# A change to a kernel

A Trainium2 kernel in Tile for eight cores. Each change is traced through the code before it is run; then its result is given, and at the end why.

## The inputs

From the reference program:

~~~python
kernel_name = 'mk_hybrid_d1_jaxref_r8_a6402f'
~~~

The reference program's inputs, by name, type and shape, before any split over the cores:

~~~text
L0_attn_a_x: bfloat16 [16, 512, 128]
L0_attn_a_w_in: bfloat16 [384, 128]
L0_attn_a_b_in: bfloat16 [384]
L0_attn_a_w_out: bfloat16 [128, 128]
L0_attn_a_b_out: bfloat16 [128]
L0_attn_b_Wqkv: bfloat16 [384, 128]
L0_attn_b_Wo: bfloat16 [128, 128]
L0_attn_b_log_xi: bfloat16 [16]
L0_attn_b_pi_gate_logit: bfloat16 [16]
L0_attn_b_e_gate_logit: bfloat16 [16]
L0_ffn_gate_w: bfloat16 [16, 128]
L0_ffn_Wg: bfloat16 [16, 256, 128]
L0_ffn_Wu: bfloat16 [16, 256, 128]
L0_ffn_Wd: bfloat16 [16, 128, 256]
L0_ffn_Ws_g: bfloat16 [256, 128]
L0_ffn_Ws_u: bfloat16 [256, 128]
L0_ffn_Ws_d: bfloat16 [128, 256]
~~~

## The kernel

This version passes the check below. Parts that the changes do not touch are left out, as marked.

~~~python
import math
import numpy as np
import concourse.bass as bass
import concourse.tile as tile
from concourse import mybir
F32 = mybir.dt.float32
BF = mybir.dt.bfloat16
HF = mybir.dt.float16
I32 = mybir.dt.int32
AF = mybir.ActivationFunctionType
OP = mybir.AluOpType
AX = mybir.AxisListType
NB = 2
H = 16
RS8 = 1.0 / math.sqrt(8.0)
NEG = -30000.0
BOUND = 60.0
MAGIC = 12582912.0
def input_shard_spec():
    return {"L0_attn_a_x": (("core_a", "core_b", "hbm"), None, None)}
def _consts():
    p = np.arange(128)
    ident = np.eye(128, dtype=np.float32)
    tri = (p[:, None] <= p[None, :]).astype(np.float32)
    ones = np.ones((128, 128), np.float32)
# ... lines 26 to 29 left out
    iota1 = np.broadcast_to((np.arange(64) + 1.0)[None, :], (128, 64))
# ... lines 31 to 40 left out
def kernel(tc, ins, outs):
    nc = tc.nc
    V, A, G, T, S = nc.vector, nc.scalar, nc.gpsimd, nc.tensor, nc.sync
# ... lines 44 to 49 left out
    with es:
        cp = es.enter_context(tc.tile_pool(name="cp", bufs=1))
        wp = es.enter_context(tc.tile_pool(name="wp", bufs=2))
        pp = es.enter_context(tc.tile_pool(name="pp", bufs=2, space=bass.MemoryType.PSUM))
        def PW(name="W"):
            return pp.tile([128, 512], F32, name="pw", tag="W", bufs=3)
        def PWB():
            return pp.tile([128, 1024], HF, name="pwb", tag="W", bufs=3)
        def PS2():
            return pp.tile([128, 2, 512], F32, name="ps2", tag="S", bufs=2)
        PX = ins["L0_attn_a_x"]
        xs_all = cp.tile([128, NB, 128], BF, name="xs")
        S.dma_start(out=xs_all[:], in_=PX[:, :, :].rearrange("b (p r) d -> p b r d", r=4)[:, :, 0, :])
        xs = [xs_all[:, b:b + 1, :] for b in range(NB)]
        cf = cp.tile([128, cf_np.shape[1]], F32, name="cf")
        S.dma_start(out=cf[:], in_=cf_d[:, :])
        winT = cp.tile([128, 1, 384], BF, name="winT")
        S.dma_start_transpose(out=winT[:], in_=ins["L0_attn_a_w_in"][:, :])
        binb = cp.tile([128, 384], BF, name="binb")
        S.dma_start(out=binb[:], in_=ins["L0_attn_a_b_in"][:].unsqueeze(0).to_broadcast([128, 384]))
        cb = cp.tile([128, cb_np.shape[1]], HF, name="cb")
        S.dma_start(out=cb[:], in_=cb_d[:, :])
        gv = cp.tile([128, 3, 16], BF, name="gv")
        for i, nm in enumerate(["L0_attn_b_pi_gate_logit", "L0_attn_b_e_gate_logit", "L0_attn_b_log_xi"]):
            S.dma_start(out=gv[:, i, :], in_=ins[nm][:].unsqueeze(0).to_broadcast([128, 16]))
        woaT = cp.tile([128, 1, 128], BF, name="woaT")
        S.dma_start_transpose(out=woaT[:], in_=ins["L0_attn_a_w_out"][:, :])
        bout = cp.tile([1, 128], BF, name="bout")
        S.dma_start(out=bout[:], in_=ins["L0_attn_a_b_out"][:].unsqueeze(0))
        xb_all = cp.tile([128, NB, 4, 128], BF, name="xb")
        S.dma_start(out=xb_all[:], in_=PX[:, :, :].rearrange("b (j p) d -> p b j d", p=128))
        xb = [xb_all[:, b] for b in range(NB)]
        gwT = cp.tile([128, 1, 16], BF, name="gwT")
        S.dma_start_transpose(out=gwT[:], in_=ins["L0_ffn_gate_w"][:, :])
        wqkvT = cp.tile([128, 1, 384], BF, name="wqkvT")
        S.dma_start_transpose(out=wqkvT[:], in_=ins["L0_attn_b_Wqkv"][:, :])
        wobT = cp.tile([128, 1, 128], BF, name="wobT")
        S.dma_start_transpose(out=wobT[:], in_=ins["L0_attn_b_Wo"][:, :])
        wsg = cp.tile([128, 1, 256], BF, name="wsg")
        S.dma_start_transpose(out=wsg[:], in_=ins["L0_ffn_Ws_g"][:, :])
        wsu = cp.tile([128, 1, 256], BF, name="wsu")
        S.dma_start_transpose(out=wsu[:], in_=ins["L0_ffn_Ws_u"][:, :])
        wsd = cp.tile([128, 2, 128], BF, name="wsd")
        S.dma_start_transpose(out=wsd[:], in_=ins["L0_ffn_Ws_d"][:, :])
        wgT = cp.tile([128, 1, 4096], BF, name="wgT")
        S.dma_start_transpose(out=wgT[:], in_=ins["L0_ffn_Wg"][:, :, :].rearrange("e f d -> (e f) d"))
        wuT = cp.tile([128, 1, 4096], BF, name="wuT")
        S.dma_start_transpose(out=wuT[:], in_=ins["L0_ffn_Wu"][:, :, :].rearrange("e f d -> (e f) d"))
        wdT = cp.tile([128, 2, 2048], BF, name="wdT")
        S.dma_start_transpose(out=wdT[:], in_=ins["L0_ffn_Wd"][:, :, :].rearrange("e d f -> (e d) f"))
        o = 0
        def take(w):
            nonlocal o
            r = cb[:, o:o + w]
            o += w
            return r
        ident = take(128)
        tri = take(128)
        ones = take(128)
# ... lines 109 to 112 left out
        iota1 = take(64).rearrange("p (s t) -> p s t", t=2).unsqueeze(1).to_broadcast([128, 16, 32, 2])
        ind = take(512)
        identf = cf[:, 0:128]
# ... lines 116 to 119 left out
        zeros = cp.tile([1, 288], HF, name="zeros")
        G.memset(zeros[:], 0.0)
        QK, VA = [], []
        for b in range(NB):
            t = cp.tile([128, 4, 2, 16, 32], HF, name=f"QK{b}")
            V.memset(t[:].rearrange("p j c h r -> p (j c h r)"), 0.0)
            QK.append(t)
            v = cp.tile([128, 4, 16, 9], HF, name=f"VA{b}")
            G.memset(v[:], 1.0)
            VA.append(v)
        gw32 = cp.tile([128, 16], F32, name="gw32")
        G.tensor_copy(gw32[:], gwT[:, 0, :])
        win32 = cp.tile([128, 384], F32, name="win32")
        G.tensor_copy(win32[:], winT[:, 0, :])
        woa32 = cp.tile([128, 128], F32, name="woa32")
        G.tensor_copy(woa32[:], woaT[:, 0, :])
        def layernorm(x, nb, outb, out32=None):
            st = wp.tile([128, 4, 6], F32, name="st")
            mv = wp.tile([128, 4, 2], F32, name="mv")
            for j in range(nb):
                V.bn_stats(st[:, j, :], x[:, j, :])
            for j in range(nb):
                V.bn_aggr(mv[:, j, :], st[:, j, :])
            ve = wp.tile([128, 4], F32, name="ve")
            V.tensor_scalar(ve[:, 0:nb], mv[:, 0:nb, 1], 1e-5, None, op0=OP.add)
            rs = wp.tile([128, 4], F32, name="rs")
            G.tensor_tensor(rs[:, 0:nb], ve[:, 0:nb], mhalf[:, 0:nb], op=OP.pow)
            for j in range(nb):
                dst = out32 if out32 is not None else outb
                V.tensor_scalar(dst[:, j, :], x[:, j, :], mv[:, j, 0:1], rs[:, j:j + 1],
                                op0=OP.subtract, op1=OP.mult)
            if out32 is not None and outb is not None:
                G.tensor_copy(outb[:, 0:nb, :], out32[:, 0:nb, :])
        def attn_a(b):
            xn = wp.tile([128, 1, 128], F32, name="xna")
# ... lines 155 to 158 left out
            xnT = wp.tile([128, 128], F32, name="xnaT")
# ... lines 160 to 163 left out
            qkv = wp.tile([128, 48, 8], F32, name="qkva")
            V.tensor_tensor(qkv[:].rearrange("p h d -> p (h d)"), pq[:, 0:384], binb[:], op=OP.add)
            qk = wp.tile([128, 32, 32], HF, name="qka")
# ... lines 167 to 173 left out
            va = wp.tile([128, 16, 17], HF, name="vaa")
# ... lines 175 to 181 left out
            qkT = wp.tile([128, 8, 128], HF, name="qkaT")
            V.tensor_copy(qkT[:], ptq[:].rearrange("p (a b) -> p a b", b=128))
            def QT(h, sg_):
                return qkT[32 * (h % 4):32 * (h % 4) + 24, h // 4, 64 * sg_:64 * sg_ + 64]
            def KT(h, sg_):
                return qkT[32 * (h % 4):32 * (h % 4) + 24, 4 + h // 4, 64 * sg_:64 * sg_ + 64]
            mx = wp.tile([128, 4, 4], F32, name="mxa")
# ... lines 189 to 207 left out
            qT2 = wp.tile([128, 4, 128], HF, name="qaT2")
            V.tensor_copy(qT2[:], ptq2[:, 0:512].rearrange("p (a b) -> p a b", b=128))
            pT = wp.tile([128, 4, 4, 64], HF, name="pTa")
# ... lines 211 to 233 left out
            rc = wp.tile([128, 16], F32, name="rca")
            V.reciprocal(rc[:], pov[:, :, 16])
            ol = wp.tile([128, 16, 8], F32, name="ola")
            V.tensor_copy(ol[:], pov[:, :, 8:16])
            on = wp.tile([128, 16, 8], F32, name="ona")
# ... lines 239 to 243 left out
            oT = wp.tile([128, 128, 4], F32, name="oTa")
# ... lines 245 to 252 left out
            y = wp.tile([128, 4, 128], F32, name="x1", tag=f"x1_{b}", bufs=1)
            V.tensor_tensor(y[:], pr[:].rearrange("p (j d) -> p j d", d=128), xb[b], op=OP.add)
            x1[b] = y
        def ffn(b, x, li, y=None):
            h32 = wp.tile([128, 4, 128], F32, name="h32", bufs=1)
            hb = wp.tile([128, 4, 128], HF, name="hb")
            layernorm(x, 4, hb, h32)
            if li == 1:
                x16 = wp.tile([128, 4, 128], HF, name="x16")
                G.tensor_copy(x16[:], x[:])
            pt = PW()
            for j in range(4):
                T.transpose(pt[:, 128 * j:128 * j + 128], h32[:, j, :], identf)
            hT32 = wp.tile([128, 512], F32, name="hT32", bufs=1)
            A.copy(hT32[:], pt[:])
            hT = wp.tile([128, 512], HF, name="hT")
            V.tensor_copy(hT[:], pt[:])
            yield
            pl = PW()
            lg = pl[:, 0:64].rearrange("p (j e) -> p j e", e=16)
            for j in range(4):
                T.matmul(lg[:, j, :], hT32[:, 128 * j:128 * j + 128], gw32[:], start=True, stop=True)
            mx = wp.tile([128, 4], F32, name="mxg")
            V.tensor_reduce(out=mx[:], in_=lg, axis=AX.X, op=OP.max)
            lm = wp.tile([128, 4, 16], F32, name="lm")
            V.tensor_tensor(lm[:], lg, mx[:].unsqueeze(2).to_broadcast([128, 4, 16]), op=OP.subtract)
            ex = wp.tile([128, 4, 16], F32, name="ex")
            A.activation(out=ex[:], in_=lm[:], func=AF.Exp)
            sm = wp.tile([128, 4], F32, name="smg")
            V.tensor_reduce(out=sm[:], in_=ex[:], axis=AX.X, op=OP.add)
            rc = wp.tile([128, 4], F32, name="rcg")
            V.reciprocal(rc[:], sm[:])
            sc = wp.tile([128, 2, 2, 16], F32, name="sc")
            V.tensor_tensor(sc[:].rearrange("p b a e -> p a b e"), ex[:].rearrange("p (a b) e -> p a b e", b=2),
                            rc[:].rearrange("p (a b) -> p a b", b=2).unsqueeze(3).to_broadcast([128, 2, 2, 16]),
                            op=OP.mult)
            scb = wp.tile([128, 2, 2, 16], HF, name="scb")
# ... lines 290 to 292 left out
            for par in range(2):
                T.transpose(ps[0:32, 128 * par:128 * par + 128], sc[:, par].rearrange("p a e -> p (a e)"), identf)
            scT = wp.tile([32, 256], F32, name="scT")
            V.tensor_copy(scT[:], ps[0:32, 0:256])
            top = wp.tile([32, 64], F32, name="top")
            wk = wp.tile([32, 256], F32, name="wk")
            cur = scT
            for r in range(8):
                yield
# ... lines 302 to 305 left out
            yield
            tsw = wp.tile([32, 64], F32, name="tsw")
            V.stream_shuffle(tsw[:], top[:], [(i + 16) % 32 for i in range(32)])
            tm = wp.tile([32, 64], F32, name="tm")
            V.tensor_tensor(tm[:], top[:], tsw[:, ::-1], op=OP.max)
            thr = wp.tile([32, 1], F32, name="thr")
            V.tensor_reduce(out=thr[:], in_=tm[:], axis=AX.X, op=OP.min)
            msk = wp.tile([32, 256], HF, name="msk")
# ... lines 314 to 316 left out
            for par in range(2):
                T.transpose(pm[:, 32 * par:32 * par + 32], msk[:, 128 * par:128 * par + 128], ident[0:32, 0:32])
            mt = wp.tile([128, 2, 2, 16], HF, name="mt")
            V.tensor_copy(mt[:].rearrange("p a b e -> p b a e"),
                          pm[:, 0:64].rearrange("p (b a e) -> p b a e", b=2, a=2))
            mtv = mt[:].rearrange("p a b e -> p (a b) e")
            pc = PW()
            pos = pc[:, 0:64].rearrange("p (j e) -> p j e", e=16)
            for i in range(3):
                T.matmul(pos[:, i + 1:4, :], ones, mtv[:, i:i + 1, :].to_broadcast([128, 3 - i, 16]),
                         start=(i == 0), stop=False, skip_group_check=True)
            T.matmul(pc[:, 0:64], tri, mt[:].rearrange("p a b e -> p (a b e)"), start=False, stop=True,
                     skip_group_check=True)
            yield
            pmk = wp.tile([128, 4, 16, 2], HF, name="pmk")
            V.tensor_tensor(pmk[:], pos.unsqueeze(3).to_broadcast([128, 4, 16, 2]),
                            mtv.unsqueeze(3).to_broadcast([128, 4, 16, 2]), op=OP.mult)
            sel = wp.tile([128, 4, 16, 64], HF, name="sel")
            for j in range(4):
                yield
                V.tensor_tensor(sel[:, j].rearrange("p e (s t) -> p e s t", t=2), iota1,
                                pmk[:, j].unsqueeze(2).to_broadcast([128, 16, 32, 2]), op=OP.is_equal)
            self_ = sel[:].rearrange("p j e s -> p j (e s)")
            xg = wp.tile([128, 16, 64], HF, name="xg")
            for n in range(2):
                yield
                pg = PW()
                for j in range(4):
                    T.matmul(pg[:], hb[:, j, :], self_[:, j, 512 * n:512 * n + 512], start=(j == 0), stop=(j == 3))
                dst = xg[:, 8 * n:8 * n + 8, :].rearrange("p e s -> p (e s)")
                src = pg[:]
                if n == 0:
                    V.tensor_copy(dst, src)
                else:
                    A.copy(dst, src)
            yield
            pwt = PW()
            wv = pwt[:, 0:16].rearrange("p (q e) -> p q e", e=2)
            for q in range(8):
                for j in range(4):
                    T.matmul(wv[:, q, :], self_[:, j, 128 * q:128 * q + 128],
                             scb[:, j % 2, j // 2, 2 * q:2 * q + 2], start=(j == 0), stop=(j == 3), skip_group_check=True)
            wsl = wp.tile([128, 8], F32, name="wsl")
            V.tensor_copy(wsl[0:64, :], wv[0:64, :, 0])
            V.tensor_copy(wsl[64:128, :], wv[64:128, :, 1])
            selT = wp.tile([128, 8, 512], HF, name="selT")
            for q2 in range(4):
                yield
                ptb = PWB()
                for qq in range(2):
                    q = 2 * q2 + qq
                    for j in range(4):
                        T.transpose(ptb[:, 512 * qq + 128 * j:512 * qq + 128 * j + 128],
                                    self_[:, j, 128 * q:128 * q + 128], ident)
                dst = selT[:, 2 * q2:2 * q2 + 2, :].rearrange("p a t -> p (a t)")
                if q2 % 2 == 0:
                    V.tensor_copy(dst, ptb[:])
                else:
                    A.copy(dst, ptb[:])
            yield "front"
            hs = wp.tile([128, 2, 512], HF, name="hs")
            gl = wp.tile([128, 512], HF, name="gls")
            for f in range(2):
                yield
                gu = PS2()
                T.matmul(gu[:, 0, :], wsg[:, 0, 128 * f:128 * f + 128], hT[:], start=True, stop=True)
                T.matmul(gu[:, 1, :], wsu[:, 0, 128 * f:128 * f + 128], hT[:], start=True, stop=True)
                gl = wp.tile([128, 512], HF, name="gls")
                A.activation(out=gl[:], in_=gu[:, 0, :], func=AF.Gelu)
                V.tensor_tensor(hs[:, f, :], gl[:], gu[:, 1, :], op=OP.mult)
            eo = wp.tile([128, 8, 128], HF, name="eo")
            for e4 in range(4):
# ... lines 389 to 400 left out
                gl = wp.tile([128, 512], HF, name="gle")
                A.activation(out=gl[:], in_=gu[:, 0, :], func=AF.Gelu)
                he = wp.tile([128, 4, 2, 64], HF, name="he")
# ... lines 404 to 429 left out
            if li == 0:
                y = wp.tile([128, 4, 128], F32, name="xf", tag=f"xf{li}_{b}", bufs=1)
# ... lines 432 to 437 left out
        def make_qT(b):
            qT = []
            for g in range(4):
                ptb = PWB()
                for c in range(2):
                    for j in range(4):
                        T.transpose(ptb[:, 512 * c + 128 * j:512 * c + 128 * j + 128],
                                    QK[b][:, j, c, 4 * g:4 * g + 4, :], ident)
                t = wp.tile([128, 2, 512], HF, name="qkT", tag=f"qkT{g}")
                V.tensor_copy(t[:].rearrange("p c t -> p (c t)"), ptb[:])
                qT.append(t)
            return qT
        def attn_b(b, x):
            xn = wp.tile([128, 4, 128], HF, name="xnb", tag="hb")
# ... lines 452 to 456 left out
            xnT = wp.tile([128, 512], HF, name="xnbT")
            V.tensor_copy(xnT[:], pt[:, 0:512])
            qk, va = QK[b], VA[b]
            n2 = wp.tile([128, 4, 2, 16], F32, name="n2", bufs=1)
            tcv = tcos[:].rearrange("p (j g) -> p j g", j=4)
            tsv = tsin[:].rearrange("p (j g) t -> p j g t", j=4)
            for j in range(4):
# ... lines 464 to 466 left out
                sq = wp.tile([128, 32, 8], F32, name="sq")
                A.activation(out=sq[:].rearrange("p h d -> p (h d)"), in_=pq[:, 0:256], func=AF.Square)
                V.tensor_reduce(out=n2[:, j].rearrange("p c h -> p (c h)"), in_=sq[:], axis=AX.X, op=OP.add)
                t1 = wp.tile([128, 2, 64, 2], F32, name="t1")
                t2 = wp.tile([128, 2, 64, 2], F32, name="t2")
# ... lines 472 to 480 left out
            n1 = wp.tile([128, 16], F32, name="n1")
# ... lines 482 to 484 left out
            km = wp.tile([16, 1], F32, name="km")
            V.tensor_reduce(out=km[:], in_=pn[0:16, 0:128], axis=AX.X, op=OP.max)
            dg = wp.tile([16, 16], F32, name="dg")
# ... lines 488 to 490 left out
            qk2 = wp.tile([128, 4, 16], F32, name="qk2")
# ... lines 492 to 496 left out
            qT = make_qT(b)
            yield "qT"
            on = wp.tile([128, 4, 16, 8], HF, name="onb")
            rmin = wp.tile([128, 2], F32, name="rmin")
            for hf in range(2):
                po = pp.tile([128, 4, 8, 9], F32, name="po", tag="O", bufs=1)
                T.matmul(po[:], zeros[0:1, 0:128], zeros[0:1, 0:288], start=True, stop=False, skip_group_check=True)
                for hp in range(4):
                    for kbs in ((0,), (1,), (2, 3)):
# ... lines 506 to 512 left out
                        for kb in kbs:
# ... lines 514 to 518 left out
                            for i in range(2):
                                h = 8 * hf + 2 * hp + i
                                r0 = 32 * (h % 4)
                                t = qT[h // 4]
                                T.matmul(ps[:, i, c0:c0 + w], t[r0:r0 + 32, 1, 128 * kb:128 * kb + 128],
                                         t[r0:r0 + 32, 0, 128 * kb:512], start=False, stop=True,
                                         skip_group_check=True)
                        pT = wp.tile([128, 2, 512], BF, name="pTb", bufs=3)
# ... lines 527 to 535 left out
                rc = wp.tile([128, 4, 8], F32, name="rcb")
# ... lines 537 to 542 left out
            x3[b] = out_b(b, x, on)
        def out_b(b, x, on):
            ptb = PWB()
            for j in range(4):
                T.transpose(ptb[:, 128 * j:128 * j + 128], on[:, j].rearrange("p h d -> p (h d)"), ident)
            oT = wp.tile([128, 512], HF, name="oTb")
            V.tensor_copy(oT[:], ptb[:, 0:512])
            pr = PW()
            for j in range(4):
                js = slice(128 * j, 128 * j + 128)
                T.matmul(pr[:, js], oT[:, js], wobT[:, 0, :], start=True, stop=True)
            x3 = wp.tile([128, 4, 128], F32, name="x3", tag=f"x1_{b}", bufs=1)
            V.tensor_tensor(x3[:], pr[:].rearrange("p (j d) -> p j d", d=128), x[:], op=OP.add)
            return x3
        def attn_b_slow(b, x):
            qT = make_qT(b)
            va = VA[b]
            on = wp.tile([128, 4, 16, 8], HF, name="onb")
            for h in range(H):
                r0 = 32 * (h % 4)
                t = qT[h // 4]
                for qb in range(4):
                    nk = 128 * (qb + 1)
                    ps = PW()
                    T.matmul(ps[:, nk - 128:nk], ident, mk_qk, start=True, stop=False, skip_group_check=True)
                    T.matmul(ps[:, 0:nk], t[r0:r0 + 12, 0, 128 * qb:128 * qb + 128], t[r0:r0 + 12, 1, 0:nk],
                             start=False, stop=True, skip_group_check=True)
                    mx = wp.tile([128, 1], F32, name="mxs")
                    V.tensor_reduce(out=mx[:], in_=ps[:, 0:nk], axis=AX.X, op=OP.max)
                    nm = wp.tile([128, 1], F32, name="nms")
                    V.tensor_scalar(nm[:], mx[:], -RS8, None, op0=OP.mult)
                    pe_ = wp.tile([128, 512], HF, name="pes", bufs=1)
                    A.activation(out=pe_[:, 0:nk], in_=ps[:, 0:nk], func=AF.Exp, scale=RS8, bias=nm[:])
                    ptb = PWB()
                    for kb in range(qb + 1):
                        T.transpose(ptb[:, 128 * kb:128 * kb + 128], pe_[:, 128 * kb:128 * kb + 128], ident)
                    pts = wp.tile([128, 512], HF, name="pts", bufs=1)
                    V.tensor_copy(pts[:, 0:nk], ptb[:, 0:nk])
                    po = PW()
                    for kb in range(qb + 1):
                        T.matmul(po[:, 0:9], pts[:, 128 * kb:128 * kb + 128], va[:, kb, h, :],
                                 start=(kb == 0), stop=(kb == qb))
                    rc = wp.tile([128, 1], F32, name="rcs")
                    V.reciprocal(rc[:], po[:, 8:9])
                    V.tensor_scalar(on[:, qb, h, :], po[:, 0:8], rc[:], None, op0=OP.mult)
            return out_b(b, x, on)
        def part(g, mark=None):
            for m in g:
                if mark is not None and m == mark:
                    return
                yield
        def drive(*ps):
            live = [[g, 0, n] for g, n in ps]
            while live:
                q = min(live, key=lambda t: t[1] / t[2])
                try:
                    next(q[0])
                    q[1] += 1
                except StopIteration:
                    live.remove(q)
        x1, x2, x3, x4 = [None] * 2, [None] * 2, [None] * 2, [None] * 2
        drive((attn_a(0), 10), (attn_a(1), 10))
        ge = cp.tile([128, 3, 16], F32, name="ge")
        A.activation(out=ge[:], in_=gv[:], func=AF.Exp, scale=-1.0)
        sg = cp.tile([128, 2, 16], F32, name="sg")
        V.tensor_scalar(sg[:], ge[:, 0:2, :], 1.0, None, op0=OP.add)
        sgr = cp.tile([128, 2, 16], F32, name="sgr")
        V.reciprocal(sgr[:], sg[:])
        cdec = cp.tile([128, 16], F32, name="cdec")
        V.tensor_tensor(cdec[:], sgr[:, 1, :], ge[:, 2, :], op=OP.mult)
        V.tensor_scalar(cdec[:], cdec[:], math.sqrt(8.0), None, op0=OP.mult)
        chi = cp.tile([128, 16], HF, name="chi")
        V.tensor_copy(chi[:], cdec[:])
        clo = cp.tile([128, 16], HF, name="clo")
        V.tensor_tensor(clo[:], cdec[:], chi[:], op=OP.subtract)
        th = cp.tile([128, 4, 16, 4], F32, name="th")
# ... lines 619 to 622 left out
        nn = cp.tile([128, 256], F32, name="nn")
        V.tensor_scalar(nn[:], thf, 1.0 / (2 * math.pi), MAGIC, op0=OP.mult, op1=OP.add)
        V.tensor_scalar(nn[:], nn[:], MAGIC, None, op0=OP.subtract)
        rr = cp.tile([128, 256], F32, name="rr")
# ... lines 627 to 629 left out
        ra = cp.tile([128, 256], F32, name="ra")
        V.scalar_tensor_tensor(ra[:], rr[:], -1.0, rr[:], op0=OP.mult, op1=OP.min)
        V.tensor_scalar(ra[:], ra[:], math.pi / 2, None, op0=OP.add)
        tcos = cp.tile([128, 256], F32, name="tcos")
        A.activation(out=tcos[:], in_=ra[:], func=AF.Sin)
        tsin = cp.tile([128, 256, 2], F32, name="tsin")
        A.activation(out=tsin[:, :, 1], in_=rr[:], func=AF.Sin)
        V.tensor_scalar(tsin[:, :, 0], tsin[:, :, 1], -1.0, None, op0=OP.mult)
        def aug(b):
            t = QK[b]
            for r, src in ((8, chi), (9, clo)):
                G.tensor_copy(t[:, :, 0, :, r], src[:].unsqueeze(1).to_broadcast([128, 4, 16]))
                G.tensor_scalar(t[:, :, 1, :, r + 2], src[:].unsqueeze(1).to_broadcast([128, 4, 16]), -1.0, None,
                                op0=OP.mult)
                G.tensor_copy(t[:, :, 0, :, r + 2], posc.unsqueeze(2).to_broadcast([128, 4, 16]))
                G.tensor_copy(t[:, :, 1, :, r], posc.unsqueeze(2).to_broadcast([128, 4, 16]))
            G.memset(t[:, :, 1, :, 12], 1.0)
        for b in range(NB):
            aug(b)
        bad = cp.tile([128, 4], F32, name="bad")
        for b in range(NB):
            x4[b] = cp.tile([128, 4, 128], BF, name=f"x4_{b}")
        f0, f1 = ffn(0, x1[0], 0), ffn(1, x1[1], 0)
        drive((part(f0, "front"), 24))
        drive((f0, 7), (part(f1, "front"), 20))
        b0 = attn_b(0, x2[0])
        drive((f1, 8), (part(b0, "qT"), 8))
        b1 = attn_b(1, x2[1])
        drive((b0, 25), (part(b1, "qT"), 25))
        g0 = ffn(0, x3[0], 1, x4[0])
        drive((b1, 25), (part(g0, "front"), 24))
        g1 = ffn(1, x3[1], 1, x4[1])
        drive((g0, 7), (part(g1, "front"), 20))
        drive((g1, 7))
        pb = PW()
        T.matmul(pb[0:1, 0:4], onesf[:, 0:1], bad[:], start=True, stop=True)
        fl = wp.tile([1, 1], F32, name="fl")
        V.tensor_reduce(out=fl[:], in_=pb[0:1, 0:4], axis=AX.X, op=OP.add)
        fi = wp.tile([1, 1], I32, name="fi")
        V.tensor_copy(fi[:], fl[:])
        nbad = nc.values_load(fi[0:1, 0:1], engines=(mybir.EngineType.Activation, mybir.EngineType.PE,
                                                     mybir.EngineType.DVE, mybir.EngineType.Pool),
                              min_val=0, max_val=512)
        with tc.If(nbad > 0):
            for b in range(NB):
                drive((ffn(b, attn_b_slow(b, x2[b]), 1, x4[b]), 1))
        ov = out[:, :, :].rearrange("(r b) (p j) d -> b p r (j d)", b=2, j=4)
        for b in range(NB):
# ... lines 678 to 685 left out
~~~

## The check

Each version is built for the chip and then run in the instruction-level simulator with its race detector on. The run must end, and the outputs must be finite and agree with the reference within bounds. A version can fail by a data race, a semaphore race, a deadlock, NaN or inf, wrong values, a read of memory that it has not written, or a refusal by the build. The simulator fills memory that was never written with NaN and refuses most reads of bytes that still belong to an earlier tile. Tile gives a tile its slot at its first write; tiles of one tag take their slots in the order in which the code first writes them, while other ready work may be reordered; a deadlock over slots is found when the kernel is built.

## Change 1, to the kernel above

~~~diff
--- before.py
+++ after.py
@@ -133,7 +133,7 @@
         G.tensor_copy(win32[:], winT[:, 0, :])
         woa32 = cp.tile([128, 128], F32, name="woa32")
         G.tensor_copy(woa32[:], woaT[:, 0, :])
-        def layernorm(x, nb, outb, out32=None):
+        def layernorm(x, nb, outb, out32=None, act=()):
             st = wp.tile([128, 4, 6], F32, name="st")
             mv = wp.tile([128, 4, 2], F32, name="mv")
             for j in range(nb):
@@ -144,10 +144,17 @@
             V.tensor_scalar(ve[:, 0:nb], mv[:, 0:nb, 1], 1e-5, None, op0=OP.add)
             rs = wp.tile([128, 4], F32, name="rs")
             G.tensor_tensor(rs[:, 0:nb], ve[:, 0:nb], mhalf[:, 0:nb], op=OP.pow)
+            dst = out32 if out32 is not None else outb
+            if act:
+                nm = wp.tile([128, 4], F32, name="lnm")
+                V.scalar_tensor_tensor(nm[:, 0:nb], mv[:, 0:nb, 0], -1.0, rs[:, 0:nb], op0=OP.mult, op1=OP.mult)
             for j in range(nb):
-                dst = out32 if out32 is not None else outb
-                V.tensor_scalar(dst[:, j, :], x[:, j, :], mv[:, j, 0:1], rs[:, j:j + 1],
-                                op0=OP.subtract, op1=OP.mult)
+                if j in act:
+                    A.activation(out=dst[:, j, :], in_=x[:, j, :], func=AF.Identity, scale=rs[:, j:j + 1],
+                                 bias=nm[:, j:j + 1])
+                else:
+                    V.tensor_scalar(dst[:, j, :], x[:, j, :], mv[:, j, 0:1], rs[:, j:j + 1],
+                                    op0=OP.subtract, op1=OP.mult)
             if out32 is not None and outb is not None:
                 G.tensor_copy(outb[:, 0:nb, :], out32[:, 0:nb, :])
         def attn_a(b):
@@ -253,137 +260,149 @@
             y = wp.tile([128, 4, 128], F32, name="x1", tag=f"x1_{b}", bufs=1)
             V.tensor_tensor(y[:], pr[:].rearrange("p (j d) -> p j d", d=128), xb[b], op=OP.add)
             x1[b] = y
-        def ffn(b, x, li, y=None):
-            h32 = wp.tile([128, 4, 128], F32, name="h32", bufs=1)
-            hb = wp.tile([128, 4, 128], HF, name="hb")
-            layernorm(x, 4, hb, h32)
-            if li == 1:
-                x16 = wp.tile([128, 4, 128], HF, name="x16")
-                G.tensor_copy(x16[:], x[:])
-            pt = PW()
-            for j in range(4):
-                T.transpose(pt[:, 128 * j:128 * j + 128], h32[:, j, :], identf)
-            hT32 = wp.tile([128, 512], F32, name="hT32", bufs=1)
-            A.copy(hT32[:], pt[:])
-            hT = wp.tile([128, 512], HF, name="hT")
-            V.tensor_copy(hT[:], pt[:])
-            yield
+        def ffn(xin, li, ys=None):
+            hT, hb, x16, hs, xg, wsl, selT, sel, eo = [{} for _ in range(9)]
             pl = PW()
-            lg = pl[:, 0:64].rearrange("p (j e) -> p j e", e=16)
-            for j in range(4):
-                T.matmul(lg[:, j, :], hT32[:, 128 * j:128 * j + 128], gw32[:], start=True, stop=True)
-            mx = wp.tile([128, 4], F32, name="mxg")
+            lgv = pl[:, 0:128].rearrange("p (b j e) -> p b j e", b=2, e=16)
+            for b in range(NB):
+                x = xin[b]
+                h32 = wp.tile([128, 4, 128], F32, name="h32", bufs=2)
+                hb[b] = wp.tile([128, 4, 128], HF, name="hb")
+                layernorm(x, 4, hb[b], h32, act=(2, 3))
+                if li == 1:
+                    x16[b] = wp.tile([128, 4, 128], HF, name="x16")
+                    G.tensor_copy(x16[b][:], x[:])
+                yield
+                pt = PW()
+                for j in range(4):
+                    T.transpose(pt[:, 128 * j:128 * j + 128], h32[:, j, :], identf)
+                hT32 = wp.tile([128, 512], F32, name="hT32", bufs=1)
+                A.copy(hT32[:], pt[:])
+                hT[b] = wp.tile([128, 512], HF, name="hT")
+                V.tensor_copy(hT[b][:], pt[:])
+                yield
+                for j in range(4):
+                    T.matmul(lgv[:, b, j, :], hT32[:, 128 * j:128 * j + 128], gw32[:], start=True, stop=True,
+                             skip_group_check=True)
+            lg = pl[:, 0:128].rearrange("p (j e) -> p j e", e=16)
+            mx = wp.tile([128, 8], F32, name="mxg")
             V.tensor_reduce(out=mx[:], in_=lg, axis=AX.X, op=OP.max)
-            lm = wp.tile([128, 4, 16], F32, name="lm")
-            V.tensor_tensor(lm[:], lg, mx[:].unsqueeze(2).to_broadcast([128, 4, 16]), op=OP.subtract)
-            ex = wp.tile([128, 4, 16], F32, name="ex")
+            lm = wp.tile([128, 8, 16], F32, name="lm", bufs=1)
+            V.tensor_tensor(lm[:], lg, mx[:].unsqueeze(2).to_broadcast([128, 8, 16]), op=OP.subtract)
+            ex = wp.tile([128, 8, 16], F32, name="ex", bufs=1)
             A.activation(out=ex[:], in_=lm[:], func=AF.Exp)
-            sm = wp.tile([128, 4], F32, name="smg")
+            sm = wp.tile([128, 8], F32, name="smg")
             V.tensor_reduce(out=sm[:], in_=ex[:], axis=AX.X, op=OP.add)
-            rc = wp.tile([128, 4], F32, name="rcg")
+            rc = wp.tile([128, 8], F32, name="rcg")
             V.reciprocal(rc[:], sm[:])
-            sc = wp.tile([128, 2, 2, 16], F32, name="sc")
-            V.tensor_tensor(sc[:].rearrange("p b a e -> p a b e"), ex[:].rearrange("p (a b) e -> p a b e", b=2),
-                            rc[:].rearrange("p (a b) -> p a b", b=2).unsqueeze(3).to_broadcast([128, 2, 2, 16]),
+            sc = wp.tile([128, 2, 4, 16], F32, name="sc", bufs=1)
+            V.tensor_tensor(sc[:], ex[:].rearrange("p (q r) e -> p r q e", r=2),
+                            rc[:].rearrange("p (q r) -> p r q", r=2).unsqueeze(3).to_broadcast([128, 2, 4, 16]),
                             op=OP.mult)
-            scb = wp.tile([128, 2, 2, 16], HF, name="scb")
+            scb = wp.tile([128, 2, 4, 16], HF, name="scb", bufs=1)
             G.tensor_copy(scb[:], sc[:])
             yield
             ps = PW()
             for par in range(2):
-                T.transpose(ps[0:32, 128 * par:128 * par + 128], sc[:, par].rearrange("p a e -> p (a e)"), identf)
-            scT = wp.tile([32, 256], F32, name="scT")
-            V.tensor_copy(scT[:], ps[0:32, 0:256])
-            top = wp.tile([32, 64], F32, name="top")
-            wk = wp.tile([32, 256], F32, name="wk")
+                T.transpose(ps[0:64, 128 * par:128 * par + 128], sc[:, par].rearrange("p a e -> p (a e)"), identf)
+            scT = wp.tile([64, 256], F32, name="scT", bufs=1)
+            V.tensor_copy(scT[:], ps[0:64, 0:256])
+            top = wp.tile([64, 64], F32, name="top", bufs=1)
+            wk = wp.tile([64, 256], F32, name="wk", bufs=1)
+            def shared(b, f):
+                gu = PS2()
+                T.matmul(gu[:, 0, :], wsg[:, 0, 128 * f:128 * f + 128], hT[b][:], start=True, stop=True)
+                T.matmul(gu[:, 1, :], wsu[:, 0, 128 * f:128 * f + 128], hT[b][:], start=True, stop=True)
+                gl = wp.tile([128, 512], HF, name="gls")
+                A.activation(out=gl[:], in_=gu[:, 0, :], func=AF.Gelu)
+                if f == 0:
+                    hs[b] = wp.tile([128, 2, 512], HF, name="hs")
+                V.tensor_tensor(hs[b][:, f, :], gl[:], gu[:, 1, :], op=OP.mult)
             cur = scT
             for r in range(8):
-                yield
                 V.max(top[:, 8 * r:8 * r + 8], cur[:])
                 if r < 7:
                     V.match_replace(wk[:], top[:, 8 * r:8 * r + 8], cur[:], -1e30)
                     cur = wk
-            yield
-            tsw = wp.tile([32, 64], F32, name="tsw")
+                if r % 2 == 0:
+                    shared(r // 4, (r // 2) % 2)
+                yield
+            tsw = wp.tile([64, 64], F32, name="tsw", bufs=1)
             V.stream_shuffle(tsw[:], top[:], [(i + 16) % 32 for i in range(32)])
-            tm = wp.tile([32, 64], F32, name="tm")
+            tm = wp.tile([64, 64], F32, name="tm", bufs=1)
             V.tensor_tensor(tm[:], top[:], tsw[:, ::-1], op=OP.max)
-            thr = wp.tile([32, 1], F32, name="thr")
+            thr = wp.tile([64, 1], F32, name="thr")
             V.tensor_reduce(out=thr[:], in_=tm[:], axis=AX.X, op=OP.min)
-            msk = wp.tile([32, 256], HF, name="msk")
+            msk = wp.tile([64, 256], HF, name="msk", bufs=1)
             V.tensor_scalar(msk[:], scT[:], thr[:], None, op0=OP.is_ge)
             yield
             pm = PWB()
             for par in range(2):
-                T.transpose(pm[:, 32 * par:32 * par + 32], msk[:, 128 * par:128 * par + 128], ident[0:32, 0:32])
-            mt = wp.tile([128, 2, 2, 16], HF, name="mt")
-            V.tensor_copy(mt[:].rearrange("p a b e -> p b a e"),
-                          pm[:, 0:64].rearrange("p (b a e) -> p b a e", b=2, a=2))
-            mtv = mt[:].rearrange("p a b e -> p (a b) e")
+                T.transpose(pm[:, 64 * par:64 * par + 64], msk[:, 128 * par:128 * par + 128], ident[0:64, 0:64])
+            mt = wp.tile([128, 4, 2, 16], HF, name="mt")
+            V.tensor_copy(mt[:].rearrange("p q r e -> p r q e"),
+                          pm[:, 0:128].rearrange("p (r q e) -> p r q e", r=2, e=16))
+            mtv = mt[:].rearrange("p (b a) r e -> p b (a r) e", b=2)
             pc = PW()
-            pos = pc[:, 0:64].rearrange("p (j e) -> p j e", e=16)
+            pos = pc[:, 0:128].rearrange("p (b j e) -> p b j e", b=2, e=16)
             for i in range(3):
-                T.matmul(pos[:, i + 1:4, :], ones, mtv[:, i:i + 1, :].to_broadcast([128, 3 - i, 16]),
+                T.matmul(pos[:, :, i + 1:4, :], ones, mtv[:, :, i:i + 1, :].to_broadcast([128, 2, 3 - i, 16]),
                          start=(i == 0), stop=False, skip_group_check=True)
-            T.matmul(pc[:, 0:64], tri, mt[:].rearrange("p a b e -> p (a b e)"), start=False, stop=True,
+            T.matmul(pc[:, 0:128], tri, mt[:].rearrange("p q r e -> p (q r e)"), start=False, stop=True,
                      skip_group_check=True)
-            yield
-            pmk = wp.tile([128, 4, 16, 2], HF, name="pmk")
-            V.tensor_tensor(pmk[:], pos.unsqueeze(3).to_broadcast([128, 4, 16, 2]),
-                            mtv.unsqueeze(3).to_broadcast([128, 4, 16, 2]), op=OP.mult)
-            sel = wp.tile([128, 4, 16, 64], HF, name="sel")
-            for j in range(4):
-                yield
-                V.tensor_tensor(sel[:, j].rearrange("p e (s t) -> p e s t", t=2), iota1,
-                                pmk[:, j].unsqueeze(2).to_broadcast([128, 16, 32, 2]), op=OP.is_equal)
-            self_ = sel[:].rearrange("p j e s -> p j (e s)")
-            xg = wp.tile([128, 16, 64], HF, name="xg")
-            for n in range(2):
-                yield
-                pg = PW()
+            pmk = wp.tile([128, 8, 16, 2], HF, name="pmk", bufs=1)
+            V.tensor_tensor(pmk[:], pc[:, 0:128].rearrange("p (j e) -> p j e", e=16).unsqueeze(3)
+                            .to_broadcast([128, 8, 16, 2]),
+                            mt[:].rearrange("p q r e -> p (q r) e").unsqueeze(3).to_broadcast([128, 8, 16, 2]),
+                            op=OP.mult)
+            yield
+            for b in range(NB):
+                sel[b] = wp.tile([128, 4, 16, 64], HF, name="sel")
                 for j in range(4):
-                    T.matmul(pg[:], hb[:, j, :], self_[:, j, 512 * n:512 * n + 512], start=(j == 0), stop=(j == 3))
-                dst = xg[:, 8 * n:8 * n + 8, :].rearrange("p e s -> p (e s)")
-                src = pg[:]
-                if n == 0:
-                    V.tensor_copy(dst, src)
-                else:
-                    A.copy(dst, src)
-            yield
-            pwt = PW()
-            wv = pwt[:, 0:16].rearrange("p (q e) -> p q e", e=2)
-            for q in range(8):
-                for j in range(4):
-                    T.matmul(wv[:, q, :], self_[:, j, 128 * q:128 * q + 128],
-                             scb[:, j % 2, j // 2, 2 * q:2 * q + 2], start=(j == 0), stop=(j == 3), skip_group_check=True)
-            wsl = wp.tile([128, 8], F32, name="wsl")
-            V.tensor_copy(wsl[0:64, :], wv[0:64, :, 0])
-            V.tensor_copy(wsl[64:128, :], wv[64:128, :, 1])
-            selT = wp.tile([128, 8, 512], HF, name="selT")
-            for q2 in range(4):
-                yield
-                ptb = PWB()
-                for qq in range(2):
-                    q = 2 * q2 + qq
+                    eng = G if j == 3 else V
+                    eng.tensor_tensor(sel[b][:, j].rearrange("p e (s t) -> p e s t", t=2), iota1,
+                                      pmk[:, 4 * b + j].unsqueeze(2).to_broadcast([128, 16, 32, 2]), op=OP.is_equal)
+                    yield
+            for b in range(NB):
+                sf = sel[b][:].rearrange("p j e s -> p j (e s)")
+                xg[b] = wp.tile([128, 16, 64], HF, name="xg")
+                for n in range(2):
+                    pg = PW()
                     for j in range(4):
-                        T.transpose(ptb[:, 512 * qq + 128 * j:512 * qq + 128 * j + 128],
-                                    self_[:, j, 128 * q:128 * q + 128], ident)
-                dst = selT[:, 2 * q2:2 * q2 + 2, :].rearrange("p a t -> p (a t)")
-                if q2 % 2 == 0:
-                    V.tensor_copy(dst, ptb[:])
-                else:
-                    A.copy(dst, ptb[:])
-            yield "front"
-            hs = wp.tile([128, 2, 512], HF, name="hs")
-            gl = wp.tile([128, 512], HF, name="gls")
-            for f in range(2):
-                yield
-                gu = PS2()
-                T.matmul(gu[:, 0, :], wsg[:, 0, 128 * f:128 * f + 128], hT[:], start=True, stop=True)
-                T.matmul(gu[:, 1, :], wsu[:, 0, 128 * f:128 * f + 128], hT[:], start=True, stop=True)
-                gl = wp.tile([128, 512], HF, name="gls")
-                A.activation(out=gl[:], in_=gu[:, 0, :], func=AF.Gelu)
-                V.tensor_tensor(hs[:, f, :], gl[:], gu[:, 1, :], op=OP.mult)
+                        T.matmul(pg[:], hb[b][:, j, :], sf[:, j, 512 * n:512 * n + 512], start=(j == 0), stop=(j == 3))
+                    A.copy(xg[b][:, 8 * n:8 * n + 8, :].rearrange("p e s -> p (e s)"), pg[:])
+                    yield
+                pwt = PW()
+                wv = pwt[:, 0:16].rearrange("p (q e) -> p q e", e=2)
+                for q in range(8):
+                    for j in range(4):
+                        T.matmul(wv[:, q, :], sf[:, j, 128 * q:128 * q + 128],
+                                 scb[:, j % 2, 2 * b + j // 2, 2 * q:2 * q + 2], start=(j == 0), stop=(j == 3),
+                                 skip_group_check=True)
+                wsl[b] = wp.tile([128, 8], F32, name="wsl")
+                V.tensor_copy(wsl[b][0:64, :], wv[0:64, :, 0])
+                V.tensor_copy(wsl[b][64:128, :], wv[64:128, :, 1])
+                yield
+            for b in range(NB):
+                sf = sel[b][:].rearrange("p j e s -> p j (e s)")
+                selT[b] = wp.tile([128, 8, 512], HF, name="selT")
+                for q2 in range(4):
+                    ptb = PWB()
+                    for qq in range(2):
+                        q = 2 * q2 + qq
+                        for j in range(4):
+                            T.transpose(ptb[:, 512 * qq + 128 * j:512 * qq + 128 * j + 128],
+                                        sf[:, j, 128 * q:128 * q + 128], ident)
+                    dst = selT[b][:, 2 * q2:2 * q2 + 2, :].rearrange("p a t -> p (a t)")
+                    if q2 % 2 == 0:
+                        V.tensor_copy(dst, ptb[:])
+                    else:
+                        A.copy(dst, ptb[:])
+                    yield
+                yield from ffn_back(b, xin[b], li, None if ys is None else ys[b], x16, hs[b], xg[b], wsl[b], selT[b])
+        def ffn_back(b, x, li, y, x16, hs, xg, wsl, selT):
+            if li == 1:
+                x16 = x16[b]
             eo = wp.tile([128, 8, 128], HF, name="eo")
             for e4 in range(4):
                 yield
@@ -435,18 +454,17 @@
                 yf = y[:].rearrange("p j d -> p (j d)")
                 V.tensor_copy(yf[:, 0:256], po[:, 0:256])
                 A.copy(yf[:, 256:512], po[:, 256:512])
-        def make_qT(b):
-            qT = []
-            for g in range(4):
+        def make_qT(b, qT, c):
+            for g2 in range(2):
                 ptb = PWB()
-                for c in range(2):
+                for gg in range(2):
                     for j in range(4):
-                        T.transpose(ptb[:, 512 * c + 128 * j:512 * c + 128 * j + 128],
-                                    QK[b][:, j, c, 4 * g:4 * g + 4, :], ident)
-                t = wp.tile([128, 2, 512], HF, name="qkT", tag=f"qkT{g}")
+                        T.transpose(ptb[:, 512 * gg + 128 * j:512 * gg + 128 * j + 128],
+                                    QK[b][:, j, c, 8 * g2 + 4 * gg:8 * g2 + 4 * gg + 4, :], ident)
+                t = wp.tile([128, 2, 512], HF, name="qkT", tag=f"qkT{c}{g2}")
                 V.tensor_copy(t[:].rearrange("p c t -> p (c t)"), ptb[:])
-                qT.append(t)
-            return qT
+                for gg in range(2):
+                    qT[c, 2 * g2 + gg] = t[:, gg, :]
         def attn_b(b, x):
             xn = wp.tile([128, 4, 128], HF, name="xnb", tag="hb")
             layernorm(x, 4, xn)
@@ -478,6 +496,9 @@
                                 t2[:].rearrange("p c (h f) t -> p c h (f t)", h=16), op=OP.add)
                 A.copy(va[:, j, :, 0:8], pq[:, 256:384].rearrange("p (h d) -> p h d", d=8))
             yield
+            qT = {}
+            make_qT(b, qT, 1)
+            yield
             n1 = wp.tile([128, 16], F32, name="n1")
             V.tensor_reduce(out=n1[:], in_=n2[:, :, 1, :].rearrange("p j h -> p h j"), axis=AX.X, op=OP.max)
             pn = PW()
@@ -494,7 +515,7 @@
             V.tensor_scalar(qk2[:], qk2[:], -0.5 / bd, 0.5 * bd, op0=OP.mult, op1=OP.add)
             V.tensor_scalar(qk[:, :, 0, :, 12], qk2[:], 0.0, -60000.0, op0=OP.min, op1=OP.max)
             yield
-            qT = make_qT(b)
+            make_qT(b, qT, 0)
             yield "qT"
             on = wp.tile([128, 4, 16, 8], HF, name="onb")
             rmin = wp.tile([128, 2], F32, name="rmin")
@@ -519,9 +540,8 @@
                             for i in range(2):
                                 h = 8 * hf + 2 * hp + i
                                 r0 = 32 * (h % 4)
-                                t = qT[h // 4]
-                                T.matmul(ps[:, i, c0:c0 + w], t[r0:r0 + 32, 1, 128 * kb:128 * kb + 128],
-                                         t[r0:r0 + 32, 0, 128 * kb:512], start=False, stop=True,
+                                T.matmul(ps[:, i, c0:c0 + w], qT[1, h // 4][r0:r0 + 32, 128 * kb:128 * kb + 128],
+                                         qT[0, h // 4][r0:r0 + 32, 128 * kb:512], start=False, stop=True,
                                          skip_group_check=True)
                         pT = wp.tile([128, 2, 512], BF, name="pTb", bufs=3)
                         A.activation(out=pT[:, :, 0:n], in_=ps[:, :, 0:n], func=AF.Exp, scale=RS8)
@@ -540,8 +560,9 @@
                                     rc[:, j, :].unsqueeze(2).to_broadcast([128, 8, 8]), op=OP.mult)
             yield
             V.tensor_scalar(bad[:, 2 * b:2 * b + 2], rmin[:], 1e-27, None, op0=OP.is_lt)
-            x3[b] = out_b(b, x, on)
-        def out_b(b, x, on):
+            x3[b] = wp.tile([128, 4, 128], F32, name="x3", tag=f"x1_{b}", bufs=1)
+            out_b(b, x, on, x3[b])
+        def out_b(b, x, on, y):
             ptb = PWB()
             for j in range(4):
                 T.transpose(ptb[:, 128 * j:128 * j + 128], on[:, j].rearrange("p h d -> p (h d)"), ident)
@@ -551,21 +572,20 @@
             for j in range(4):
                 js = slice(128 * j, 128 * j + 128)
                 T.matmul(pr[:, js], oT[:, js], wobT[:, 0, :], start=True, stop=True)
-            x3 = wp.tile([128, 4, 128], F32, name="x3", tag=f"x1_{b}", bufs=1)
-            V.tensor_tensor(x3[:], pr[:].rearrange("p (j d) -> p j d", d=128), x[:], op=OP.add)
-            return x3
-        def attn_b_slow(b, x):
-            qT = make_qT(b)
+            V.tensor_tensor(y[:], pr[:].rearrange("p (j d) -> p j d", d=128), x[:], op=OP.add)
+        def attn_b_slow(b, x, y):
+            qT = {}
+            make_qT(b, qT, 1)
+            make_qT(b, qT, 0)
             va = VA[b]
             on = wp.tile([128, 4, 16, 8], HF, name="onb")
             for h in range(H):
                 r0 = 32 * (h % 4)
-                t = qT[h // 4]
                 for qb in range(4):
                     nk = 128 * (qb + 1)
                     ps = PW()
                     T.matmul(ps[:, nk - 128:nk], ident, mk_qk, start=True, stop=False, skip_group_check=True)
-                    T.matmul(ps[:, 0:nk], t[r0:r0 + 12, 0, 128 * qb:128 * qb + 128], t[r0:r0 + 12, 1, 0:nk],
+                    T.matmul(ps[:, 0:nk], qT[0, h // 4][r0:r0 + 12, 128 * qb:128 * qb + 128], qT[1, h // 4][r0:r0 + 12, 0:nk],
                              start=False, stop=True, skip_group_check=True)
                     mx = wp.tile([128, 1], F32, name="mxs")
                     V.tensor_reduce(out=mx[:], in_=ps[:, 0:nk], axis=AX.X, op=OP.max)
@@ -585,7 +605,7 @@
                     rc = wp.tile([128, 1], F32, name="rcs")
                     V.reciprocal(rc[:], po[:, 8:9])
                     V.tensor_scalar(on[:, qb, h, :], po[:, 0:8], rc[:], None, op0=OP.mult)
-            return out_b(b, x, on)
+            out_b(b, x, on, y)
         def part(g, mark=None):
             for m in g:
                 if mark is not None and m == mark:
@@ -649,18 +669,10 @@
         bad = cp.tile([128, 4], F32, name="bad")
         for b in range(NB):
             x4[b] = cp.tile([128, 4, 128], BF, name=f"x4_{b}")
-        f0, f1 = ffn(0, x1[0], 0), ffn(1, x1[1], 0)
-        drive((part(f0, "front"), 24))
-        drive((f0, 7), (part(f1, "front"), 20))
-        b0 = attn_b(0, x2[0])
-        drive((f1, 8), (part(b0, "qT"), 8))
-        b1 = attn_b(1, x2[1])
-        drive((b0, 25), (part(b1, "qT"), 25))
-        g0 = ffn(0, x3[0], 1, x4[0])
-        drive((b1, 25), (part(g0, "front"), 24))
-        g1 = ffn(1, x3[1], 1, x4[1])
-        drive((g0, 7), (part(g1, "front"), 20))
-        drive((g1, 7))
+        drive((ffn(x1, 0), 1))
+        b0, b1 = attn_b(0, x2[0]), attn_b(1, x2[1])
+        drive((part(b0, "qT"), 8), (part(b1, "qT"), 10))
+        drive((b0, 25), (b1, 50))
         pb = PW()
         T.matmul(pb[0:1, 0:4], onesf[:, 0:1], bad[:], start=True, stop=True)
         fl = wp.tile([1, 1], F32, name="fl")
@@ -668,13 +680,13 @@
         fi = wp.tile([1, 1], I32, name="fi")
         V.tensor_copy(fi[:], fl[:])
         nbad = nc.values_load(fi[0:1, 0:1], engines=(mybir.EngineType.Activation, mybir.EngineType.PE,
-                                                     mybir.EngineType.DVE, mybir.EngineType.Pool),
+                                                     mybir.EngineType.DVE),
                               min_val=0, max_val=512)
         with tc.If(nbad > 0):
             for b in range(NB):
-                drive((ffn(b, attn_b_slow(b, x2[b]), 1, x4[b]), 1))
+                attn_b_slow(b, x2[b], x3[b])
         ov = out[:, :, :].rearrange("(r b) (p j) d -> b p r (j d)", b=2, j=4)
-        for b in range(NB):
+        def exchange(b):
             ev = QK[b][:].rearrange("p j c h r -> p (j c h r)").rearrange("p (r f) -> p r f", r=8).bitcast(BF)
             mine = x4[b][:].rearrange("p j d -> p (j d)")
             with tc.collective(replica_groups=[list(range(8))], shared_outs=[ev], sems=1) as cc:
@@ -683,3 +695,6 @@
                 cc.wait_inc(recv, inc, acquire=[ev])
             for r in range(0, 8, 4):
                 S.dma_start(out=ov[b, :, r:r + 4], in_=ev[:, r:r + 4, :])
+        drive((ffn(x3, 1, x4), 1))
+        exchange(0)
+        exchange(1)
~~~

### Trace

1. Hunks in order.
- `layernorm`: gains `act`, tile `lnm`, Identity activations for blocks 2 and 3.
- `ffn`: handles both batches. Logits go to `pl[:, 0:128]`, routing runs on 64 partitions, `shared` moves into the top-k loop, the last block of `sel` goes to Pool, and `h32` gets 2 buffers. The back half becomes `ffn_back`.
- `make_qT(b, qT, c)`: tags `qkT{c}{g2}`, one side per call.
- `attn_b`: K is transposed before the bound is computed, with one more `yield`; the score matmuls index `qT[c, g]`.
- `out_b`, `attn_b_slow`: write into a given `x3[b]`.
- Drives: one ffn, then `b0` and `b1` side by side from their start.
- `values_load` loses Pool. The second ffn moves after the `If`; `exchange` becomes a function.

2. `layernorm`. `nm` = (mean * -1) * rs, and the activation gives x*rs + nm = (x - mean)*rs. `nm` and `rs` are [128,1] fp32 SBUF operands. The Trainium skill states that ACTIVATE takes scale and bias as per-partition pointers. `nm` is written under the same `if act:` that guards its reads, and the G copy to `outb` follows all four blocks. This closes.

3. Does the shared `pl` bank lose the batch 0 logits when batch 1 issues `start=True`? The flag clears written-bits, not data, by the skill's PSUM page. Each logit block is a single matmul, so nothing accumulates later. W slots: pt0, `pl`, pt1 are three tiles in three slots; pt0 frees after its two copies. This also closes.

4. Routing indices. `ex` index 4b+j splits into q = 2b + j//2, r = j%2; `scb[:, j % 2, 2 * b + j // 2]` matches. The transposes give rows 16q+e, so batch b fills quadrant b. The shuffle `(i + 16) % 32` swaps the two halves inside each quadrant, which is what a 64-partition operand needs if the 32-entry mask acts per quadrant. The mask transpose writes 64 columns per parity and `mt` reads them as `(r q e)`: consistent.

5. Prefix counts in `pc`. For i=0 the `start=True` matmul writes blocks 1..3 of both batches. i=1 adds to 2..3, and i=2 adds to 3. `tri` adds there and overwrites block 0, whose bits are clear. Right for both batches: 128 columns, one bank.

6. Pool's `sel` block: `eng = G if j == 3 else V` reads `iota1` and `pmk`, both SBUF, so the ban on PSUM for Pool is respected. `shared` takes (0,0), (0,1), (1,0), (1,1) at r = 0, 2, 4, 6; `hT`, `hs`, `xg`, `wsl`, `selT` have two slots for two batches. `ffn_back` gets its values after they are written. SBUF growth is about one `h32` (2 KiB), offset by dropped second buffers.

7. `make_qT`: heads 8*g2+4*gg.. are group 2*g2+gg, stored as `qT[c, 2 * g2 + gg]`; the score matmul uses side 1 stationary and side 0 moving, as before. The later write to column 12 is to side 0 only, and side 0 is transposed after it. Printed lines do not change side 1 in between.

8. `drive((part(b0, "qT"), 8), (part(b1, "qT"), 10))`. Before, `b1` was started only after `b0` had passed "qT". Now the front halves are interleaved. Which single-buffered tags do they share? `n2 = wp.tile([128, 4, 2, 16], F32, name="n2", bufs=1)`. It is first written by the j=0 `V.tensor_reduce(out=n2[:, j]...` and read until `n1` and, seemingly, `qk2`. Tag `sq` has two slots.

9. Where do the yields fall? Lines 453-456 and 464-466 are left out, so a yield in the j loop is not printed. Weight 8 for the old front half fits it: the printed yields are one after the loop, one before `make_qT`, and the mark. A yield ahead of the j loop and one per j make the eight resumptions. The run below takes that layout, which is an inference.

10. Run of `drive` (count/8 against count/10, ties to `b0`). Segments: 0-1 layernorm, transposes and the `xnT` copy, 2-5 j=0..3, 6 K transposes, 7 bound, 8 Q transposes. Order: b0.0, b1.0, b1.1, b0.1, b1.2, b0.2, b1.3, b0.3, b1.4, b0.4, b1.5, b1.6, b0.5, b1.7. So `b1` writes `n2` first and holds the only slot until b1.7. The reduce of b0.2 cannot write until then.

11. Slots of `sq`, in code order b1j0, b0j0, b1j1, b0j1, b1j2:
- b1j0 takes a slot, is reduced into b1's `n2`, and frees it.
- b0j0 takes a slot; its only printed reader, the reduce into b0's `n2`, is blocked, so the slot stays held.
- b1j1 takes the other slot and frees it.
- b0j1 takes that slot and is held too.
- b1j2 finds no slot.

b1's `n2` is therefore never finished, so its `n1` reduce (which reads all four j) never runs and the slot is never released. The cycle is: b0 reduce -> `n2` slot -> b1 `n1` -> b1 j=2 reduce -> `sq` slot -> b0 reduce.

12. Can reordering break it? Tiles of one tag are first written in code order, so b0's `n2` cannot precede b1's, nor can b1j2's `sq` pass b0j1's. Other ready work touches neither slot. If the loop held no yield, all four reductions of one batch would come together. The other batch would then take its `sq` slots after them in code order. The cycle of step 11 thus rests on the per-j yield.

13. Remaining places. `x3[b]` is written by `out_b` and, in the `If`, rewritten by the same name before ffn reads it. The slow path prints no Pool instruction, so dropping Pool from `values_load` leaves no visible reader there. `exchange(b)` reuses `QK[b]` after its last transposes and `x4[b]` after ffn; it closes on Tile's own tracking.

14. Weighing: the routing, PSUM and rename changes hold on the printed lines. The two interleaved front halves share one `n2` slot and two `sq` slots in an order that closes a cycle on every schedule, given a yield per j. The forecast is a deadlock over slots, found when the kernel is built.

Verdict before the run: it deadlocks (chance of passing: 13 in 100).

### Result

The version was refused by the build.

~~~text
AssertionError: tensor_tensor on nc.gpsimd: is_equal with in0 dt.float16, in1 dt.float16 and out dt.float16 has no Pool-engine datapath: with a floating-point out the Pool engine runs only pow, or add, subtract and mult on floating-point inputs (neuron-cc: NCC_IBIR766 "the Pool engine only supports pow/add/subtract/mult for float TensorTensor", or NCC_IXCG966 / NCC_IXCG083 when in0 is a 32- or 64-bit integer); use nc.vector.tensor_tensor
~~~

## Trying a fix

The message refuses a `tensor_tensor` on `nc.gpsimd` with `is_equal`, both inputs and the output float16. Change 1 brought it in with `eng = G if j == 3 else V`: at j == 3 the comparison of `iota1` with `pmk` goes to Pool, and `iota1`, `pmk` and `sel[b]` are all `HF`. With a floating-point output Pool's `tensor_tensor` runs only pow, or add, subtract and mult on floating-point inputs. Step 6 checked the memory of the operands and not the operation. The repair tried here is to run all four blocks on an engine whose `tensor_tensor` has the comparison, which the message names as `nc.vector`; the earlier version did so for every j. The other printed `G.tensor_tensor`, in `layernorm`, is a pow and is allowed. Nothing else in the merged routing depends on Pool making the fourth block.

~~~diff
--- before.py
+++ after.py
@@ -360,7 +360,6 @@
                 sel[b] = wp.tile([128, 4, 16, 64], HF, name="sel")
                 for j in range(4):
-                    eng = G if j == 3 else V
-                    eng.tensor_tensor(sel[b][:, j].rearrange("p e (s t) -> p e s t", t=2), iota1,
-                                      pmk[:, 4 * b + j].unsqueeze(2).to_broadcast([128, 16, 32, 2]), op=OP.is_equal)
+                    V.tensor_tensor(sel[b][:, j].rearrange("p e (s t) -> p e s t", t=2), iota1,
+                                    pmk[:, 4 * b + j].unsqueeze(2).to_broadcast([128, 16, 32, 2]), op=OP.is_equal)
                     yield
             for b in range(NB):
~~~

Every `is_equal` into `sel` now runs on Vector with the operands of the earlier version, so the refusal goes; no tile or byte is added. The refusal came while instructions were being traced, before slots were assigned. The cycle of steps 10 and 11 over the one `n2` slot and two `sq` slots may therefore still show. It rests on yields in left-out lines, yet the weight 8 fits them, so a second failure is more likely than a pass. Chance of passing: 35 in 100.

The patched version deadlocked.

~~~text
concourse.bass_interp.DeadlockException: Deadlock detected!
Tile po_1546 (needed by I-1547, InstMatmult from kernel.py::523) is waiting for a slot of tag 'O' of pool 'pp' (bufs=1); all of that tag's slots are held by po_1542.
Tile ps2_1578 (needed by I-1579, InstMatmult from kernel.py::537) is waiting for a slot of tag 'S' of pool 'pp' (bufs=2); all of that tag's slots are held by ps2_1548, ps2_1563.
Tile n2_1319 (needed by I-1337, InstTensorReduce from kernel.py::486) is waiting for a slot of tag 'n2' (without tag= or offset=, a tile's tag is its name) of pool 'wp' (bufs=1); all of that tag's slots are held by n2_1316.
Tile sq_1374 (needed by I-1375, InstActivation from kernel.py::485) is waiting for a slot of tag 'sq' (without tag= or offset=, a tile's tag is its name) of pool 'wp' (bufs=2); all of that tag's slots are held by sq_1335, sq_1361.
[cut]
~~~

### A second try, on top of the first

The first fault is gone: `is_equal` on Vector passed, and a second fault it hid now shows. The `n2` and `sq` lines are the cycle of steps 8 to 11: `n2_1316` has the single slot, the `n2_1319` reduce waits for it, `sq_1335` and `sq_1361` fill both slots, and `sq_1374` waits. The batch owning `n2` needs that slot to finish. The `po` and `ps2` lines show the same slip in `drive((b0, 25), (b1, 50))`: tag O has one slot, so the second `po` waits while its `pTb` tiles, three slots shared with the other batch, likely pile up. The message is cut after that. Two batches in flight need two `n2` slots, which keeps the fronts interleaved. PSUM is full (W 3, S 4, O 1 banks), so the back halves must run in turn.

~~~diff
--- before.py
+++ after.py
@@ -475,5 +475,5 @@
             V.tensor_copy(xnT[:], pt[:, 0:512])
             qk, va = QK[b], VA[b]
-            n2 = wp.tile([128, 4, 2, 16], F32, name="n2", bufs=1)
+            n2 = wp.tile([128, 4, 2, 16], F32, name="n2", bufs=2)
             tcv = tcos[:].rearrange("p (j g) -> p j g", j=4)
             tsv = tsin[:].rearrange("p (j g) t -> p j g t", j=4)
@@ -672,5 +672,6 @@
         b0, b1 = attn_b(0, x2[0]), attn_b(1, x2[1])
         drive((part(b0, "qT"), 8), (part(b1, "qT"), 10))
-        drive((b0, 25), (b1, 50))
+        drive((b0, 25))
+        drive((b1, 25))
         pb = PW()
         T.matmul(pb[0:1, 0:4], onesf[:, 0:1], bad[:], start=True, stop=True)
~~~

With two `n2` slots each batch's `sq` is reduced at once. No other printed tag in the front half has one slot, and `qkT`, `hb` and `xnbT` have two for two batches. The back halves no longer overlap in code order, so the first `po` frees before the second is needed. Space grows by 512 bytes per partition, less than the roughly 960 the routing tiles gave back on balance. Left-out lines and the untested exchange after the second ffn remain the risk. Chance of passing: 77 in 100.

The patched version passed the check.

The run confirms the three edits together, in the simulator and not on a chip. Neither `n2` nor the split drive was tested alone; that `po` alone closes a cycle is a guess at left-out yields. The front cycle keeps both back halves from running, so the `po` and `ps2` waits may only follow from it. "the back halves must run in turn" is too strong: a W slot could pay for a second `po`. "Two batches in flight need two `n2` slots" is too strong as well: enough `sq` slots for the batch that waits would also break that cycle. The patch removes the refusal and the `n2` cycle, and takes away the order in which `po` might close one. It gives up Pool's `sel` block and the overlap of the back halves.

## Why change 1 failed

The first rule comes from the build's message: with a floating-point output, Pool's `tensor_tensor` runs pow, or add, subtract and mult on floating-point inputs. Before the change, Vector made all four blocks. The builder asserts when it meets the instruction, before slots are settled.

The second rule concerns slots. When two generators are advanced in turn, a tile that lives across a `yield` needs a slot per generator, unless the one that holds the slot can reach its release without anything that the waiting one holds. The reduction of a batch's `sq` waits for its `n2`, so one `n2` slot ties the two `sq` slots of both batches together. Earlier the drives started `b1` after `b0` had reached "qT", when the first `n2` had had its printed and likely all its readers, and `b1` entered its back half after `b0` had ended. That order protected both `n2` and `po`.

On a chip. The build refuses this version, so no program exists and nothing reaches a chip.

The trace in hindsight. Step 6 went wrong. It tested only the memory of the operands ("both SBUF, so the ban on PSUM for Pool is respected") and assumed that Pool has `is_equal` for fp16. The printed line shows the operation, and the declarations show `HF`. Step 14 carried the miss on by letting the routing changes hold.

Steps 8 to 11 hold. The first try's run, past the refusal, reported the `n2` and `sq` waits that they describe, which also supports the unprinted yield per j. So step 14 forecast a real fault, but the refusal comes before it, and the deadlock was not the version's first result.

The trace followed only the front halves. It did not ask what `drive((b0, 25), (b1, 50))` does to the single `po` slot and to the shared `pTb` slots. The same run showed a wait for `po`; whether that wait would close a cycle without the `n2` one was not tested. The patched version passes with two `n2` slots and the back halves in turn, and its fronts remain interleaved.

To carry over. When a change moves an elementwise instruction to Pool, check the operation together with the input and output dtypes against what Pool runs, as well as whether its operands avoid PSUM; here a float-output `tensor_tensor` with `is_equal` is refused. When a change interleaves two generators, count the slots of each tile that lives across a yield, in SBUF and in PSUM.
